# A change to a kernel

A Trainium2 kernel in raw Bass. Each change is traced through the code before it is run; then its result is given, and at the end why.

## The inputs

From the reference program:

~~~python
kernel_name = 'mk_flamingo_gated_d2_seqx_r4_c6ae40'
~~~

The reference program's inputs, by name, type and shape:

~~~text
x: float32 [16, 128, 512]
ctx_512: float32 [16, 128, 128]
g_xattn: float32 [2]
g_ffn: float32 [2]
L0_xattn_Wq: float32 [2048, 512]
L0_xattn_w_kc_q: float32 [16, 128, 384]
L0_xattn_w_kc_kv: float32 [16, 128, 128]
L0_xattn_W_qr: float32 [16, 384, 64]
L0_xattn_W_kr: float32 [16, 128, 64]
L0_xattn_Wo: float32 [512, 2048]
L0_ffn_Wr: float32 [512, 8]
L0_ffn_br: float32 [8]
L0_ffn_W1: float32 [512, 2048]
L0_ffn_b1: float32 [2048]
L0_ffn_W2: float32 [2048, 512]
L0_ffn_b2: float32 [512]
L0_ffn_A1: float32 [8, 16, 512]
L0_ffn_B1: float32 [8, 2048, 16]
L0_ffn_A2: float32 [8, 16, 2048]
L0_ffn_B2: float32 [8, 512, 16]
L1_xattn_Wq: float32 [512, 512]
L1_xattn_Wkv_expand: float32 [1024, 128]
L1_xattn_Wout: float32 [512, 512]
L1_ffn_U: float32 [8, 512, 64]
L1_ffn_V: float32 [8, 64, 512]
L1_ffn_W1: float32 [512, 512]
L1_ffn_b1: float32 [512]
L1_ffn_W2: float32 [512, 8]
L1_ffn_b2: float32 [8]
~~~

## The kernel

This version passes the check below. Parts that the changes do not touch are left out, as marked.

~~~python
from contextlib import ExitStack
import numpy as np
import concourse.bass as bass
from concourse import mybir
ALU = mybir.AluOpType
ACT = mybir.ActivationFunctionType
AX = mybir.AxisListType.X
F32 = mybir.dt.float32
FR = mybir.dt.float32r
BF16 = mybir.dt.bfloat16
U32 = mybir.dt.uint32
NT = 2048
# ... lines 13 to 17 left out
SC3 = float(1.0 / np.sqrt(np.float32(32)))
# ... lines 19 to 21 left out
    def mark(self, key):
        self.n += 1
        assert self.at.setdefault(key, self.n) == self.n, key
        return self.sem, self.by
# ... lines 26 to 34 left out
    def mark(self, key):
        return self.count.mark((self.name, key))
    def __getitem__(self, key):
        return self.count[self.name, key]
class Psum:
    def __init__(self, on_pe, banks):
        self.on_pe, self.banks = on_pe, banks
        self.place, self.before, self.last, self.reader = {}, {}, [None] * 8, {}
    def take(self, key, bank):
        self.place[key], self.before[key], self.last[bank] = bank, self.last[bank], key
        return self.banks[bank]
    def ap(self, key):
        return self.banks[self.place[key]]
# ... lines 48 to 52 left out
    def full(self, key):
        return self.on_pe["full", key]
    def drain(self, key, reader):
        self.reader[key] = reader
        return reader.mark(("read", key))
    def drained(self, key):
        return self.reader[key]["read", key] if key in self.reader else (self.on_pe.sem, 0)
class Ring:
    def __init__(self, banks):
        self.banks, self.n = banks, 0
    def next(self):
        self.n += 1
        return self.banks[(self.n - 1) % len(self.banks)]
class Nothing:
    def then_inc(self, sem, by):
        return self
class Engine:
    def __init__(self, e):
        self.e, self.had = e, {}
    def wait_ge(self, sem, n):
        if self.e is not None and self.had.get(id(sem), 0) < n:
            self.e.wait_ge(sem, n)
            self.had[id(sem)] = n
    def matmul(self, o, w, x, start, stop):
        return self.e.matmul(o, w, x, start=start, stop=stop, skip_group_check=True) if self.e else Nothing()
    def transpose(self, o, x, ident):
        return self.e.transpose(o, x, ident) if self.e else Nothing()
    def act(self, o, x, func, **kw):
        return self.e.activation(o, x, func, **kw) if self.e else Nothing()
    def copy(self, o, x):
        return self.e.tensor_copy(o, x) if self.e else Nothing()
    def tt(self, o, a, b, op):
        return self.e.tensor_tensor(out=o, in0=a, in1=b, op=op) if self.e else Nothing()
    def ts(self, o, a, s1, s2, op0, op1):
        if self.e is None:
            return Nothing()
        if op1 is None:
            return self.e.tensor_scalar(out=o, in0=a, scalar1=s1, scalar2=None, op0=op0)
        return self.e.tensor_scalar(out=o, in0=a, scalar1=s1, scalar2=s2, op0=op0, op1=op1)
# ... lines 92 to 115 left out
def build(nc, i, out):
    ctx = ExitStack()
    with ctx:
# ... lines 119 to 127 left out
        on_pe, on_act, on_dve, on_pool = (sig(n) for n in ("on_pe", "on_act", "on_dve", "on_pool"))
        ps = Psum(on_pe, [ctx.enter_context(nc.psum_tensor(f"bank{k}", [128, 512], F32)) for k in range(8)])
# ... lines 130 to 134 left out
        idb = sb("idb", [128, 128], BF16)
        mkb = sb("mkb", [128, 128], BF16)
# ... lines 137 to 141 left out
        mv = sb("mv", [128, 2, 4, 2], F32)
        ve = sb("ve", [128, 2, 4], F32)
        rstd = sb("rstd", [128, 2, 4], F32)
        st12 = ExitStack()
        MSK = sb("MSK", [128, 2, 512], F32)
# ... lines 147 to 207 left out
        Q3, K3 = MSK[:, 0, :], MSK[:, 1, :]
# ... lines 209 to 241 left out
        d_xf = [sig(f"d_xf{k}", 16) for k in range(4)]
        t_xf = [sig(f"t_xf{k}", 16) for k in range(4)]
        d_x4 = [sig(f"d_x4{k}", 16) for k in range(8)]
        t_x4 = [sig(f"t_x4{k}", 16) for k in range(8)]
# ... lines 246 to 258 stand in the diff
            xr_before[key] = held[-5] if len(held) >= 5 else None
            held.append(key)
        def after1(m):
            return (0, m + 1) if m + 1 < NM else (1, 0)
        def after2(m):
            return (1, m + 1) if m + 1 < NM else (2, 0)
        def after3(m):
            return (2, m + 1) if m + 1 < NM else (3, 0)
        for tb in range(4):
            xr_take("ln", 0, 0, tb)
        for m in range(NM):
            for tb in range(4):
                xr_take("ln", *after1(m), tb)
            for tb in range(4):
                xr_take("fin", 0, m, tb)
        for m in range(NM):
            for tb in range(4):
                xr_take("ln", *after2(m), tb)
# ... lines 277 to 279 left out
        xr_take("ln", 2, 1, 0)
        def ln3_tiles(u):
            m, g = divmod(u, 4)
            of = after3(m) if g < 3 else ((2, m + 2) if m + 2 < NM else (3, 0))
            return [(*of, tb) for tb in ((1, 2), (3,), (), (0,))[g]] if u < 15 else []
        for u in range(16):
            for tile in ln3_tiles(u):
                xr_take("ln", *tile)
            if u % 4 == 2 and u // 4 + 1 < NM:
                xr_take("cx", u // 4 + 1)
# ... lines 290 to 295 stand in the diff
            return d_xr[xr_at[key]][key]
        def xr_free(*key):
            old = xr_before[key]
            if old is None:
                return d_xr[0].sem, 0
            if old[0] == "ln":
# ... lines 302 to 353 left out
        def wo_at(u):
            m, g = divmod(u, 4)
            if g == 3 and m >= 1:
                return [(m - 1, 0)]
            if g == 0 and m >= 2:
                return [(m - 2, 1), (m - 2, 2)]
# ... lines 360 to 372 stand in the diff
                return pe.matmul(o, w[0], x[0], False, stop)
            def ln_turn(ph, m, tb, bank):
                key = "lnT", ph, m, tb
# ... lines 376 to 382 stand in the diff
            def kv_turn(m):
                k = ps.take(("kvT", m), ring4.next())
                pe.wait_ge(*ps.free(("kvT", m)))
                pe.wait_ge(*kvr_ok[m])
# ... lines 387 to 389 left out
            def prep_a(p):
                kq = sKq.rearrange("p (h c k) -> p h c k", h=2, c=3)
                wr = sWr.rearrange("p (h c r) -> p h c r", h=2, c=3)
                k = ps.take(("M", p), ring4.next())
# ... lines 394 to 400 left out
            def prep_b(p):
                wo = sWo.rearrange("p (h n) -> p h n", h=2)
                kc = sKc.rearrange("p (h d) -> p h d", h=2)
                for h in range(2):
                    k = ps.take(("G", p, h), ring4.next())
# ... lines 406 to 410 left out
                k = ps.take(("A", p), ring4.next())
# ... lines 412 to 419 left out
            def q1(u):
                m, p = divmod(u, 8)
                hi, lo = GA[p]
                k = ps.take(("q", u), ring4.next())
# ... lines 424 to 430 left out
            def k1(u):
# ... lines 432 to 434 left out
                k = ps.take(("k", u), ring4.next())
# ... lines 436 to 439 left out
            def scores1(u):
                ks = [ps.take(("s", u, j), ring4.next()) for j in range(2)]
# ... lines 442 to 445 left out
                for b in range(4):
                    s = slice(128 * b, 128 * b + 128)
                    for j in range(2):
                        ins = pe.matmul(ks[j][:, s], Q[64 * j:64 * j + 64, s], K[64 * j:64 * j + 64, s], True, True)
                        if b == 3:
                            ins.then_inc(*ps.fill(("s", u, j)))
            def turn1(u):
                for half in range(2):
                    k = ps.take(("pt", u, half), ring4.next())
# ... lines 455 to 460 left out
            def pv1(u):
# ... lines 462 to 464 left out
                for half in range(2):
                    key = "pv", u, half
                    k = ps.take(key, ring4.next())
# ... lines 468 to 476 left out
            def wo1(u, half):
                m, p = divmod(u, 8)
                for b in (2 * half, 2 * half + 1):
                    if p == 0:
                        ps.take(("acc", m, b), b)
# ... lines 482 to 492 left out
            def router_mm(m, bank):
                k = ps.take(("rl", m), bank)
# ... lines 495 to 501 left out
            def router_t1(m, bank):
                k = ps.take(("t1", m), bank)
# ... lines 504 to 508 left out
            def router_turn(m, bank):
                k = ps.take(("rt", m), bank)
# ... lines 511 to 546 left out
            for u in range(NU + 3):
# ... lines 548 to 573 left out
                if u == 31:
                    router_mm(0, ring4.next())
                    router_t1(0, ring4.next())
                if u == 32:
                    router_turn(0, ring4.next())
                if u == 33:
                    masks_a(0, [ring4.next() for _ in range(3)])
            def stA0(F):
                f = F % 16
                h1, l1 = FB[f][0], FB[f][1]
                k = ps.take(("z1", F), 6 + F % 2)
# ... lines 585 to 597 left out
            def stB(F):
                k = ps.take(("z2", F), ps.place["z1", F])
# ... lines 600 to 603 left out
            def stCu(F):
# ... lines 605 to 607 left out
                if f == 0:
                    ps.take(("u4", m), 4)
                    ps.take(("u5", m), 5)
# ... lines 611 to 618 left out
            def stCm(F, tbs):
# ... lines 620 to 622 left out
                for b in tbs:
                    s = slice(128 * b, 128 * b + 128)
                    if f == 0:
                        ps.take(("acc2", m, b), b)
# ... lines 627 to 630 left out
            def tail_mm(m):
                pe.wait_ge(*ms2_ok[m])
# ... lines 633 to 639 left out
            for F in range(NF):
# ... lines 641 to 652 left out
                elif f == 14:
# ... lines 654 to 656 left out
                    ln_turn(*after2(m), 0, 6 + F % 2)
                    stCu(F - 1)
                    ln_turn(*after2(m), 1, 6 + F % 2)
                    stCm(F - 1, range(4))
                    ln_turn(*after2(m), 2, 6 + F % 2)
                else:
                    stB(F)
                    stCu(F - 1)
                    ln_turn(*after2(m), 3, 6 + (F - 1) % 2)
# ... lines 666 to 684 left out
            def cx_turn(m):
                src = xr_ap("cx", m)
                k = ps.take(("cxT", m), ring3.next())
# ... lines 688 to 693 left out
            def v3(m):
                for b in range(4):
                    s = slice(128 * b, 128 * b + 128)
                    k = ps.take(("v3", m, b), ring3.next())
                    pe.wait_ge(*ps.free(("v3", m, b)))
# ... lines 699 to 708 stand in the diff
                for c in range(4):
# ... lines 710 to 728 stand in the diff
                    s = slice(128 * b, 128 * b + 128)
                    for j in range(4):
# ... lines 731 to 748 stand in the diff
                    pe.wait_ge(*ps.drained(("v3", m, b)))
                for b in range(4):
                    for j in range(4):
                        h = 4 * g + j
                        ins = pe.matmul(k[32 * j:32 * j + 32, 128 * b:128 * b + 128], V3[:, b, 32 * h:32 * h + 32],
                                        PT3[:, 512 * j + 128 * b:512 * j + 128 * b + 128], True, True)
                ins.then_inc(*ps.fill(("av", u)))
            def wo3(m, b):
                s = slice(128 * b, 128 * b + 128)
                OT = OT2[m % 2]
                k = ps.take(("w3", m, b), ring3.next())
                pe.wait_ge(*ps.free(("w3", m, b)))
                for g in range(4):
                    pe.wait_ge(*ps.drained(("av", 4 * m + g)))
                    pe.wait_ge(*p3_ok["O", g])
                    ins = mm3(k[:, :], (OT[:, 0, g, s], OT[:, 1, g, s]), G3[g]["O"], g == 0, g == 3)
                ins.then_inc(*ps.fill(("w3", m, b)))
            def h4(m, ebs, ring):
                for eb in ebs:
                    k = ps.take(("h4", m, eb), ring.next())
                    pe.wait_ge(*ps.free(("h4", m, eb)))
                    pe.wait_ge(*ps.drained(("lnT", 3, m, 3)))
                    pe.wait_ge(*w4_ok["E", eb])
# ... lines 772 to 775 left out
            def logits_a(m):
                k = ps.take(("lt", m), ring8.next())
# ... lines 778 to 784 left out
            def logits_b(m):
                k = ps.take(("lg", m), ring8.next())
                pe.wait_ge(*ps.free(("lg", m)))
                pe.wait_ge(*ps.drained(("lt", m)))
# ... lines 789 to 822 stand in the diff
            for b in range(1, 4):
                wo3(3, b)
            def vx4(m, tb):
                k = ps.take(("vx", m, tb), ring8.next())
                pe.wait_ge(*ps.free(("vx", m, tb)))
                pe.wait_ge(*w4_ok["V", 3])
# ... lines 829 to 832 left out
            def turn4(m, tb):
                k = ps.take(("vt", m, tb), ring8.next())
# ... lines 835 to 839 left out
            def out4(m, tb):
                k = ps.take(("o4", m, tb), ring8.next())
                pe.wait_ge(*ps.free(("o4", m, tb)))
                pe.wait_ge(*ps.drained(("vt", m, tb)))
                pe.wait_ge(*w4_ok["U", 3])
# ... lines 845 to 848 left out
            for m in range(NM):
                more = m + 1 < NM
                if m:
# ... lines 852 to 856 left out
                    if more:
                        ln_turn(3, m + 1, 0, ring8.next())
                for tb in range(5):
# ... lines 860 to 863 left out
                    if more and tb < 4 and (tb >= 1 or m == 0):
                        ln_turn(3, m + 1, tb, ring8.next())
# ... lines 866 to 869 left out
        def scalar(ac):
            def hi_of(key, o, x):
                return ac.act(o, x, ACT.Copy).then_inc(*hi_ok.mark(key))
            def xt_free(ph, m):
# ... lines 874 to 879 left out
                if ph == 2:
                    return (tl_ok["x", 3] if m == 0 else cm_ok[63] if m == 1 else ps.full(("q3", 4 * (m - 2) + 3)))
                return ps.full(("q3", 4 * (m + 2) + 3)) if m < 2 else ps.full(("vx", m - 2, 3))
            def ln_turn(ph, m, tb):
                key = "lnT", ph, m, tb
                v = xv(xt_of(ph, m))[:, 0, :, 128 * tb:128 * tb + 128]
                ac.wait_ge(*ps.full(key))
                if tb == 0:
                    ac.wait_ge(*xt_free(ph, m))
                hi_of(key, v, ps.ap(key)[:, :].rearrange("p (c t) -> p c t", c=4))
# ... lines 890 to 900 left out
            def scores1(u):
                for j in range(2):
# ... lines 903 to 908 left out
                    for b in range(4):
                        c = 512 * j + 128 * b
                        ins = ac.act(Pb[:, c:c + 128], k[:, 128 * b:128 * b + 128], ACT.Exp, bias=S[:, b:b + 1], scale=1.0,
                                     accum_out=S[:, 4 + b:5 + b])
                    ins.then_inc(*ps.drain(("s", u, j), on_act))
            def q1(u):
# ... lines 915 to 917 left out
                ac.act(Q[:, :], ps.ap(("q", u))[:, :], ACT.Copy).then_inc(*ps.drain(("q", u), on_act))
# ... lines 919 to 932 left out
            def w_hi(f):
                for half in range(2):
# ... lines 935 to 940 left out
                    ac.act(FB[f][2 * half], fl_ap[b], ACT.Copy).then_inc(*fh_ok.mark((f, half)))
            def router_mm(m):
# ... lines 943 to 945 left out
                ac.act(rbc[0:8, :], ps.ap(("rl", m))[0:8, :], ACT.Copy).then_inc(*ps.drain(("rl", m), on_act))
            def router_t1(m):
# ... lines 948 to 952 left out
                ac.act(a1b, ps.ap(("t1", m))[:, :], ACT.Copy).then_inc(*ps.drain(("t1", m), on_act))
            def router(m):
                ac.wait_ge(*rx_ok[m])
                ac.act(rt[:, :, :], rt[:, :, :], ACT.Exp).then_inc(*re_ok.mark(m))
# ... lines 957 to 963 left out
            def masks_a(m):
# ... lines 965 to 968 left out
                ac.act(rbc, ps.ap(("mS", m))[:, :], ACT.Copy).then_inc(*ps.drain(("mS", m), on_act))
# ... lines 970 to 973 left out
            def masks_c(m):
                if m:
                    ac.wait_ge(*ms2_ok[m - 1])
                else:
                    ac.wait_ge(*kvr_ok[3])
                ac.act(MSK[:, 0, :], ps.ap(("mA", m))[:, :], ACT.Copy).then_inc(*ps.drain(("mA", m), on_act))
                ac.act(MSK[:, 1, :], ps.ap(("mR", m))[:, :], ACT.Copy).then_inc(*ps.drain(("mR", m), on_act))
            ac.wait_ge(*d_g[0])
            ac.act(tg[:, :], g4[:, :], ACT.Tanh).then_inc(*c_tg.mark(0))
            for tb in range(4):
                ln_turn(0, 0, tb)
            kv_turn(0)
            prep_b(0)
            for u in range(NU + 3):
# ... lines 988 to 998 left out
                if u < NU and 3 <= p <= 6:
                    ln_turn(*after1(m), p - 3)
# ... lines 1001 to 1017 left out
            def gelu1(F):
# ... lines 1019 to 1024 left out
                ac.act(a1b, ps.ap(("z1", F))[:, :], ACT.Gelu_apprx_tanh, bias=b1c[:, f:f + 1],
                       scale=1.0).then_inc(*ps.drain(("z1", F), on_act))
            def gelu2(F):
# ... lines 1028 to 1033 left out
                ac.act(a2b, ps.ap(("z2", F))[:, :], ACT.Gelu_apprx_tanh, bias=b1c[:, f:f + 1],
                       scale=1.0).then_inc(*ps.drain(("z2", F), on_act))
# ... lines 1036 to 1041 left out
            for F in range(NF):
# ... lines 1043 to 1047 left out
                elif f == 14:
                    gelu1(F + 1)
                    for tb in range(3):
                        ln_turn(*after2(m), tb)
                else:
                    ln_turn(*after2(m), 3)
# ... lines 1054 to 1058 left out
                        masks_a(m + 1)
                    tail(m)
                    if more:
                        masks_b(m + 1)
                        gelu1(F + 1)
# ... lines 1064 to 1073 stand in the diff
                if m:
                    ac.wait_ge(*ps.full(("v3", m - 1, 3)))
                hi_of(("cxT", m), CXT[:, 0, :], ps.ap(("cxT", m))[:, :])
            def v3(m, b):
                ac.wait_ge(*ps.full(("v3", m, b)))
                ac.wait_ge(*(ps.full(("av", 4 * m - 1)) if m else ps.full(("acc2", 3, 3))))
                ac.act(V3[:, b, :], ps.ap(("v3", m, b))[:, :], ACT.Copy).then_inc(*ps.drain(("v3", m, b), on_act))
            def exp3(u, js):
                for j in js:
                    S, k = sm3[:, u % 2, j, :], ps.ap(("s3", u, j))
                    ac.wait_ge(*nb_ok["3", u, j])
                    if u >= 2:
                        ac.wait_ge(*ps.full(("pt3", u - 2, j)))
                    for b in range(4):
# ... lines 1088 to 1094 stand in the diff
                    ac.wait_ge(*ps.full(("av", u - 1)))
                ac.act(PT3[:, 512 * b:512 * b + 512], ps.ap(("pt3", u, b))[:, :],
                       ACT.Copy).then_inc(*ps.drain(("pt3", u, b), on_act))
            def av3(u):
                m, g = divmod(u, 4)
                ac.wait_ge(*ps.full(("av", u)))
                if m >= 2:
                    ac.wait_ge(*ps.full(("w3", m - 2, 3)))
                hi_of(("av", u), OT2[m % 2][:, 0, g, :], ps.ap(("av", u))[:, :])
            def h4(m, ebs):
                for eb in ebs:
                    ac.wait_ge(*ps.full(("h4", m, eb)))
                    if m:
                        ac.wait_ge(*ps.full(("lt", m - 1)))
                    else:
                        ac.wait_ge(*ps.full(("pt3", 14, 3)))
# ... lines 1111 to 1117 stand in the diff
            for u in range(18):
                m, g = divmod(u, 4)
# ... lines 1120 to 1131 stand in the diff
                    turn3(u - 2, 2)
                if values:
# ... lines 1134 to 1139 stand in the diff
                    h4(0, (0, 1) if u == 16 else (2, 3))
                if u < 16 and g:
                    for tb in tiles3(u)[g - 1]:
                        ln_turn(*after3(m), tb)
                if u < 16 and g == 3 and m + 1 < NM:
                    cx_turn(m + 1)
                if u >= 2:
                    av3(u - 2)
            def logits(m):
                ac.wait_ge(*ps.full(("lt", m)))
                ac.wait_ge(*(ps.full(("lg", m - 1)) if m else ps.full(("s3", 15, 3))))
                ac.act(LT, ps.ap(("lt", m))[:, :], ACT.Copy).then_inc(*ps.drain(("lt", m), on_act))
# ... lines 1152 to 1157 left out
            for m in range(NM):
# ... lines 1159 to 1162 left out
                if m and more:
                    ln_turn(3, m + 1, 0)
                ac.wait_ge(*al_in[m])
                ac.act(al[:, :, :], al[:, :, :], ACT.Exp).then_inc(*al_ex.mark(m))
                for tb in range(5):
                    if tb >= 1:
                        turn4(m, tb - 1)
                    if more and tb < 4 and (tb >= 1 or m == 0):
                        ln_turn(3, m + 1, tb)
        def vector(ve_):
            e = ve_
            def lo_of(key, o, x, hi):
                e.wait_ge(*hi_ok[key])
                return e.tt(o, x, hi.bitcast(F32), ALU.subtract)
            def ln_pre(ph, m, tb):
                par = (4 * ph + m) % 2
                if ph == 3 and m:
                    x = X4[:, 4 * (m % 2) + tb, :]
                    e.wait_ge(*d_x4[4 * (m % 2) + tb][m])
                else:
                    x = xr_ap("ln", ph, m, tb)
                    e.wait_ge(*xr_ld("ln", ph, m, tb))
                e.bn_stats(st6[:, tb, :], x).then_inc(*on_dve.step())
                e.wait_ge(*on_dve.now())
                e.bn_aggr(mv[:, par, tb, :], st6[:, tb, :]).then_inc(*on_dve.step())
                e.wait_ge(*on_dve.now())
                e.ts(ve[:, par, tb:tb + 1], mv[:, par, tb, 1:2], EPS, None, ALU.add, None).then_inc(*ve_ok.mark((ph, m, tb)))
            def ln_norm(ph, m, tb):
                par = (4 * ph + m) % 2
                o = xr_ap("ln", ph, m, tb)
                x = X4[:, 4 * (m % 2) + tb, :] if ph == 3 and m else o
                e.wait_ge(*rs_ok[ph, m, tb])
                if ph == 3 and m:
                    e.wait_ge(*xr_free("ln", ph, m, tb))
                e.ts(o, x, mv[:, par, tb, 0:1], rstd[:, par, tb:tb + 1], ALU.subtract,
                     ALU.mult).then_inc(*xn_ok.mark((ph, m, tb)))
            def ln_turn(ph, m, tb):
                key = "lnT", ph, m, tb
                v = xv(xt_of(ph, m))[:, :, :, 128 * tb:128 * tb + 128]
                lo_of(key, v[:, 1], ps.ap(key)[:, :].rearrange("p (c t) -> p c t", c=4), v[:, 0]).then_inc(*ps.drain(key, on_dve))
# ... lines 1203 to 1206 left out
            def prep_a(p):
# ... lines 1208 to 1210 left out
                e.copy(Msb[:, :], ps.ap(("M", p))[:, 0:128]).then_inc(*ps.drain(("M", p), on_dve))
# ... lines 1212 to 1217 left out
            def scores1(u):
                for j in range(2):
# ... lines 1220 to 1226 left out
                    e.ts(S[:, 0:4], S[:, 0:4], -1.0, None, ALU.mult, None).then_inc(*nb_ok.mark((u, j)))
# ... lines 1228 to 1231 left out
            def k1(u):
# ... lines 1233 to 1235 left out
                e.copy(K[:, :], ps.ap(("k", u))[:, :]).then_inc(*ps.drain(("k", u), on_dve))
# ... lines 1237 to 1246 left out
            def final1(m, b):
                o = xr_ap("fin", 0, m, b)
                e.wait_ge(*xr_ld("fin", 0, m, b))
                e.wait_ge(*ps.full(("acc", m, b)))
                e.wait_ge(*c_tg[0])
                e.stt(o, ps.banks[b][:, :], tg[:, 0:1], o, ALU.mult, ALU.add).then_inc(*ps.drain(("acc", m, b), on_dve))
            def router_turn(m):
# ... lines 1254 to 1257 left out
                e.tt(rt[:, :, :], ps.ap(("rt", m))[:, 0:32].rearrange("p (t e) -> p t e", t=4),
                     brb[:, :].unsqueeze(1).to_broadcast([128, 4, 8]), ALU.add).then_inc(*ps.drain(("rt", m), on_dve))
            def router(m):
                par = m % 2
# ... lines 1262 to 1269 left out
                e.tt(rt[:, :, :], rt[:, :, :], bc(S(0), 8), ALU.subtract).then_inc(*rx_ok.mark(m))
                e.wait_ge(*re_ok[m])
# ... lines 1272 to 1303 left out
                e.tt(mB, mB, mA, ALU.subtract).then_inc(*ms_ok.mark(m))
# ... lines 1305 to 1307 left out
            def masks_a(m):
# ... lines 1309 to 1312 left out
                e.tt(a2b, ps.ap(("mA", m))[:, :], a1b, ALU.mult).then_inc(*xA_ok.mark(m))
# ... lines 1314 to 1316 left out
                e.tt(a2b, ps.ap(("mB", m))[:, :], a1b, ALU.mult).then_inc(*ps.drain(("mB", m), on_dve))
# ... lines 1318 to 1328 left out
            for u in range(NU + 3):
                m, p = divmod(u, 8)
                if u < NU and 3 <= p <= 6:
                    ln_norm(*after1(m), p - 3)
# ... lines 1333 to 1347 left out
                if u < NU and 3 <= p <= 6:
                    ln_turn(*after1(m), p - 3)
                if u < NU and 2 <= p <= 5:
                    ln_pre(*after1(m), p - 2)
# ... lines 1352 to 1365 left out
            def split1(F):
# ... lines 1367 to 1376 left out
                e.copy(H[0], a1b).then_inc(*on_dve.step())
                e.wait_ge(*on_dve.now())
                e.tt(H[1], a1b, H[0].bitcast(F32), ALU.subtract).then_inc(*on_dve.step())
            def split2(F):
                H = AHf[F % 2]
                e.wait_ge(*ps.drained(("z2", F)))
                e.copy(H[2], a2b).then_inc(*on_dve.step())
                e.wait_ge(*on_dve.now())
                e.tt(H[3], a2b, H[2].bitcast(F32), ALU.subtract).then_inc(*s2_ok.mark(F))
            def mix(F):
# ... lines 1387 to 1389 left out
                e.tt(a2b, a2b, rbc, ALU.mult).then_inc(*on_dve.step())
# ... lines 1391 to 1393 left out
                e.copy(H[4], a2b).then_inc(*on_dve.step())
                e.wait_ge(*on_dve.now())
                e.tt(H[5], a2b, H[4].bitcast(F32), ALU.subtract).then_inc(*s3_ok.mark(F))
            def tail_x(m):
                for tb in range(4):
                    o = xr_ap("tail", 1, m, tb)
                    e.wait_ge(*xr_ld("tail", 1, m, tb))
                    e.stt(o, b2b, w12c[:, m % 2, tb:tb + 1], o, ALU.mult, ALU.add).then_inc(*tl_ok2.mark((m, tb)))
            def tail_a(m):
                e.wait_ge(*ps.full(("u4", m)))
                e.wait_ge(*ps.drained(("mA", m)))
                e.tt(MSK[:, 0, :], MSK[:, 0, :], ps.banks[4][:, :], ALU.mult).then_inc(*ps.drain(("u4", m), on_dve))
                e.wait_ge(*ps.full(("u5", m)))
                e.wait_ge(*ps.drained(("mR", m)))
                e.tt(MSK[:, 1, :], MSK[:, 1, :], ps.banks[5][:, :], ALU.mult).then_inc(*ps.drain(("u5", m), on_dve))
            def tail_b(m):
# ... lines 1410 to 1412 left out
                lo_of(("tail", m), AHf[1][1], MSK[:, 0, :], AHf[1][0]).then_inc(*ms2_ok.mark(m))
            def tail_out(m):
                for tb in range(4):
                    o = xr_ap("tail", 1, m, tb)
                    e.wait_ge(*tl_ok2[m, tb])
                    e.wait_ge(*ps.full(("acc2", m, tb)))
                    e.stt(o, ps.banks[tb][:, :], w1c[:, m % 2, tb:tb + 1], o, ALU.mult,
                          ALU.add).then_inc(*ps.drain(("acc2", m, tb), on_dve))
            for F in range(NF):
                m, f = divmod(F, 16)
                more = m + 1 < NM
                if 10 <= f <= 13:
                    ln_pre(*after2(m), f - 10)
                if 11 <= f <= 14:
                    ln_norm(*after2(m), f - 11)
                split1(F)
                split2(F)
                if f == 15:
                    ln_turn(*after2(m), 3)
# ... lines 1432 to 1434 left out
                if f == 14:
                    for tb in range(3):
                        ln_turn(*after2(m), tb)
# ... lines 1438 to 1451 left out
            def v3(m):
                for b in (0, 2):
                    e.wait_ge(*ps.full(("v3", m, b)))
                    e.wait_ge(*(ps.full(("av", 4 * m - 1)) if m else ps.full(("acc2", 3, 3))))
                    e.copy(V3[:, b, :], ps.ap(("v3", m, b))[:, :]).then_inc(*ps.drain(("v3", m, b), on_dve))
            def k3(u):
# ... lines 1458 to 1463 stand in the diff
                    e.wait_ge(*nm3_ok[u - 2, j])
                e.minus_max(sm3[:, u % 2, j, 0:4], ps.ap(("s3", u, j))[:, :].rearrange("p (h l) -> p h l", h=4)).then_inc(
# ... lines 1466 to 1472 stand in the diff
                if u:
                    e.wait_ge(*ps.full(("av", u - 1)))
                e.copy(PT3[:, 512 * b:512 * b + 512], ps.ap(("pt3", u, b))[:, :]).then_inc(*ps.drain(("pt3", u, b), on_dve))
            def av3(u):
                m, g = divmod(u, 4)
                OT = OT2[m % 2]
                lo_of(("av", u), OT[:, 1, g, :], ps.ap(("av", u))[:, :], OT[:, 0, g, :]).then_inc(*ps.drain(("av", u), on_dve))
            def final3(m, b):
                e.wait_ge(*d_xf[b][m])
                e.wait_ge(*ps.full(("w3", m, b)))
                e.stt(XF[:, b, :], ps.ap(("w3", m, b))[:, :], tg[:, 2:3], XF[:, b, :], ALU.mult,
                      ALU.add).then_inc(*ps.drain(("w3", m, b), on_dve))
            cx_turn(0)
            k3(0)
            tail_out(NM - 1)
            v3(0)
            for u in range(18):
                m, g = divmod(u, 4)
# ... lines 1491 to 1503 stand in the diff
                    final3(*block)
                if u >= 2:
                    turn3(u - 2, 0)
                    turn3(u - 2, 1)
                if 1 <= u <= 16:
                    inverse(u - 1, 2)
                if 1 < u < 16:
                    k3(u)
                if 1 < u < 16 and g < 3:
                    for tb in tiles3(u)[g]:
                        ln_pre(*after3(m), tb)
                if u < 16 and g:
                    for tb in tiles3(u)[g - 1]:
                        ln_turn(*after3(m), tb)
                if u < 16 and g == 3 and m + 1 < NM:
# ... lines 1519 to 1532 stand in the diff
                    return on_dve.now()
                e.wait_ge(*ps.full(("lg", m)))
                e.wait_ge(*d_c4[3])
                e.tt(al[:, :, :], ps.ap(("lg", m))[:, 0:32].rearrange("p (t k) -> p t k", t=4),
                     b24[:, :].unsqueeze(1).to_broadcast([128, 4, 8]), ALU.add).then_inc(*ps.drain(("lg", m), on_dve))
# ... lines 1538 to 1540 left out
                e.tt(al[:, :, :], al[:, :, :], bc(s4[:, 0, :], 8), ALU.subtract).then_inc(*al_in.mark(m))
                e.wait_ge(*al_ex[m])
# ... lines 1543 to 1546 left out
                a = chain(e.tt(al[:, :, :], al[:, :, :], bc(s4[:, 1, :], 8), ALU.mult))
                return a
            def vx4(m, tb, a):
# ... lines 1550 to 1553 left out
                e.wait_ge(*(ps.full(("vt", (t - 2) // 4, (t - 2) % 4)) if t >= 2 else ps.full(("pt3", 15, 3))))
                e.tt(VX[:, tb % 2, :].rearrange("p (k r) -> p k r", k=8), ps.ap(key)[:, :].rearrange("p (k r) -> p k r", k=8),
                     bc(al[:, tb, :], 64), ALU.mult).then_inc(*ps.drain(key, on_dve))
# ... lines 1557 to 1559 left out
            def out4(m, tb):
# ... lines 1561 to 1563 left out
                e.stt(X4[:, n, :], ps.ap(("o4", m, tb))[:, :], tg[:, 3:4], X4[:, n, :], ALU.mult,
# ... lines 1565 to 1569 left out
            for m in range(NM):
                more = m + 1 < NM
                if more and m:
                    ln_pre(3, m + 1, 0)
                    ln_pre(3, m + 1, 1)
                    ln_norm(3, m + 1, 0)
                    ln_norm(3, m + 1, 1)
                if m:
# ... lines 1578 to 1580 left out
                    if more:
                        ln_turn(3, m + 1, 0)
                if m == 0:
                    ln_pre(3, 1, 0)
                    ln_pre(3, 1, 1)
                for tb in range(5):
                    if more and tb < 4 and (tb >= 2 or m == 0):
                        ln_norm(3, m + 1, tb)
# ... lines 1589 to 1592 left out
                    if more and tb < 4 and (tb >= 1 or m == 0):
                        ln_turn(3, m + 1, tb)
                    if more and tb < 2:
                        ln_pre(3, m + 1, tb + 2)
# ... lines 1597 to 1600 left out
        def gpsimd(e):
            def rstd_of(ph, m, tb):
                par = (4 * ph + m) % 2
                e.wait_ge(*ve_ok[ph, m, tb])
                e.wait_ge(*c_mh[0])
                e.tt(rstd[:, par, tb:tb + 1], ve[:, par, tb:tb + 1], mhalf[:, 0:1], ALU.pow).then_inc(*rs_ok.mark((ph, m, tb)))
            def split(hi, lo, x):
                e.copy(hi, x).then_inc(*on_pool.step())
                e.wait_ge(*on_pool.now())
                return e.tt(lo, x, hi.bitcast(F32), ALU.subtract)
            def kv_rope(m):
                cb = cs[:, 0, :].unsqueeze(1).to_broadcast([128, 4, 128])
                sl = cs[:, 1, 0:64].unsqueeze(1).to_broadcast([128, 4, 64])
                sr = cs[:, 1, 64:128].unsqueeze(1).to_broadcast([128, 4, 64])
# ... lines 1615 to 1619 left out
                e.tt(kvr[:, :, :], kvc[:, :, :], cb, ALU.mult).then_inc(*on_pool.step())
                if m:
                    e.wait_ge(*kvr_ok[m - 1])
                e.tt(tB[:, :, 0:64], kvc[:, :, 64:128], sl, ALU.mult).then_inc(*on_pool.step())
                e.tt(tB[:, :, 64:128], kvc[:, :, 0:64], sr, ALU.mult).then_inc(*kvc_rd.mark(m))
                e.wait_ge(*on_pool.now())
# ... lines 1626 to 1632 left out
            def norm1(u):
                for j in range(2):
                    v = Pb[:, 512 * j:512 * j + 512].rearrange("p (h l) -> p h l", h=4)
                    e.wait_ge(*rc_ok[u, j])
                    e.tt(v, v, bc(sm[:, j, 4:8], 128), ALU.mult).then_inc(*nm_ok.mark((u, j)))
            def router_weights():
                e.wait_ge(*d_sel[0])
                e.copy(SEL[0:24, :, :].rearrange("p a n -> p (a n)"), slots[2][0:24, :]).then_inc(*c_sel.mark(0))
# ... lines 1641 to 1646 left out
            def w_split(f, by_act):
                for half in range(2):
                    b = fl_buf[f, half]
                    hi, lo = FB[f][2 * half], FB[f][2 * half + 1]
                    if by_act:
                        e.wait_ge(*fh_ok[f, half])
                        e.tt(lo, fl_ap[b], hi.bitcast(F32), ALU.subtract).then_inc(*f_ok.mark((f, half)))
# ... lines 1654 to 1692 left out
            for F in range(NF):
# ... lines 1694 to 1696 left out
                for n in pc_step.get(F, ()):
# ... lines 1698 to 1700 left out
                    split(*dst, slots[n % 2][:, 0:w]).then_inc(*p3_ok.mark((kind, g)))
# ... lines 1702 to 1707 left out
            for n in pc_rest:
                kind, g, _, w, dst, last = pieces[n]
                e.wait_ge(*d_slot[n % 2]["p3", n])
                e.wait_ge(*cm_ok[48 + last])
                split(*dst, slots[n % 2][:, 0:w]).then_inc(*p3_ok.mark((kind, g)))
            def norm3(u, j):
# ... lines 1714 to 1719 stand in the diff
                if kind == "U":
                    e.wait_ge(*ps.full(("w3", 2, 3)))
                split(hi, lo, slots[n % 6]).then_inc(*w4_ok.mark((kind, c)))
            for u in range(18):
                m, g = divmod(u, 4)
                if 1 <= u <= 16:
                    for j in range(4):
                        norm3(u - 1, j)
# ... lines 1728 to 1736 stand in the diff
            for n in range(8, 12):
                w4_split(n)
            for m in range(NM - 1):
                for tb in range(4):
                    rstd_of(3, m + 1, tb)
        def sync(e):
            def ln_load(ph, m, tb):
                e.wait_ge(*xr_free("ln", ph, m, tb))
                if ph:
                    e.wait_ge(*stored(ph, m, tb))
                e.dma(xr_ap("ln", ph, m, tb), rows(ph, m, tb)).then_inc(*d_xr[xr_at["ln", ph, m, tb]].mark(("ln", ph, m, tb)))
            def x_load(kind, ph, m, tb):
# ... lines 1749 to 1752 left out
                e.dma(xr_ap(*key), rows(ph, m, tb)).then_inc(*d_xr[xr_at[key]].mark(key))
            def x_store(kind, ph, m, tb, acc):
                key = kind, ph, m, tb
                e.wait_ge(*ps.drained(acc))
                e.dma(rows(ph + 1, m, tb), xr_ap(*key)).then_inc(*t_xr[xr_at[key]].mark(key))
# ... lines 1758 to 1795 left out
            e.dma(idb[:, :], i["identb"]).then_inc(*d_id.mark(1))
            e.dma(mkb[:, :], i["maskb"]).then_inc(*d_id.mark(2))
# ... lines 1798 to 1841 left out
            for F in range(NF):
# ... lines 1843 to 1845 left out
                for n in pc_step.get(F, ()):
                    e.wait_ge(*(p3_ok[pieces[n - 2][0:2]] if n >= 2 else f_ok[f_last[n]]))
# ... lines 1848 to 1860 left out
            for n in pc_rest:
                e.wait_ge(*p3_ok[pieces[n - 2][0:2]])
# ... lines 1863 to 1867 left out
            def x4_load(m):
                for tb in range(4):
                    n = 4 * (m % 2) + tb
                    e.wait_ge(*(t_x4[n][m - 2] if m >= 2 else ps.full(("av", 15))))
# ... lines 1872 to 1891 left out
            for u in range(18):
# ... lines 1893 to 1897 left out
                for n in w4_step.get(u, ()):
                    if n >= 6:
                        e.wait_ge(*w4_ok[w4[n - 6][0:2]])
                    elif n < 2:
                        e.wait_ge(*p3_ok[pieces[12 if n == 0 else 11][0:2]])
# ... lines 1903 to 1948 left out
        ps.last = [None] * 8
# ... lines 1950 to 2033 left out
~~~

## The check

Each version is built for the chip and then run in the instruction-level simulator with its race detector on. The run must end, and the outputs must be finite and agree with the reference within bounds. A version can fail by a data race, a semaphore race, a deadlock, NaN or inf, wrong values, a read of memory that it has not written, or a refusal by the build. The simulator fills memory that was never written with NaN and refuses most reads of bytes that still belong to an earlier tile.

## Change 1, to the kernel above

~~~diff
--- before.py
+++ after.py
@@ -246,13 +246,13 @@
         def kinds(count, names):
             return [Part(count, n) for n in names.split()]
         wo_ok, cu_ok, cm_ok, tl_ok = kinds(on_pe, "wo_ok cu_ok cm_ok tl_ok")
-        c_tg, hi_ok, fh_ok, re_ok, al_ex = kinds(on_act, "c_tg hi_ok fh_ok re_ok al_ex")
+        c_tg, hi_ok, fh_ok, re_ok, al_ex, ex_ok = kinds(on_act, "c_tg hi_ok fh_ok re_ok al_ex ex_ok")
         ve_ok, xn_ok, nb_ok, rc_ok, rx_ok, ms_ok = kinds(on_dve, "ve_ok xn_ok nb_ok rc_ok rx_ok ms_ok")
         xA_ok, TA_ok, TB_ok, s2_ok, s3_ok, t_ok = kinds(on_dve, "xA_ok TA_ok TB_ok s2_ok s3_ok t_ok")
         ms2_ok, tl_ok2, tl_sum, al_in = kinds(on_dve, "ms2_ok tl_ok2 tl_sum al_in")
         c_mh, c_sel, rs_ok, kvc_rd, kvr_ok, kvl_ok = kinds(on_pool, "c_mh c_sel rs_ok kvc_rd kvr_ok kvl_ok")
         wkr_ok, nm_ok, f_ok, wab_ok, ba_ok = kinds(on_pool, "wkr_ok nm_ok f_ok wab_ok ba_ok")
-        p3_ok, w4_ok, nm3_ok = kinds(on_pool, "p3_ok w4_ok nm3_ok")
+        p3_ok, w4_ok, nm3_ok, xp_ok = kinds(on_pool, "p3_ok w4_ok nm3_ok xp_ok")
         xr_at, xr_before, held = {}, {}, []
         def xr_take(*key):
             xr_at[key] = len(held) % 5
@@ -290,6 +290,7 @@
         for m in range(1, NM):
             for tb in range(4):
                 xr_take("ln", 3, m, tb)
+        normed_by_pool = ((2, 1), (2, 2), (2, 3), (3, 0))
         def xr_ap(*key):
             return XR[:, xr_at[key], :]
         def xr_ld(*key):
@@ -360,13 +361,24 @@
             if g == 1 and m >= 2:
                 return [(m - 2, 3)]
             return []
+        def banks3(u):
+            return (4, 5, 6, 7) if u == 1 else (0, 1, 2, 3)
+        def seeded(u):
+            return 7 <= u < 16 and u % 4 != 2
+        def by_vector(u):
+            return (0,) if u % 4 == 1 else (0, 1)
+        mask3 = mkb[:, :].unsqueeze(1).to_broadcast([128, 4, 128])
+        def blocks3(k):
+            return k[:, :].rearrange("p (b l) -> p b l", b=4)
+        def exps_over(u, j):
+            return ex_ok["3", u, j] if seeded(u + 1) else ps.drained(("s3", u, j))
         def h3(t, c):
             return t[:, 512 * c:512 * c + 512]
         def tiles3(u):
             return ((0,), (1, 2), (3,)) if u >= 4 else ((), (0, 1, 2), (3,))
         def tensor(pe):
             ring4, ring8 = Ring((4, 5, 6, 7)), Ring((6, 7, 4, 5, 0, 1, 2, 3))
-            ring3 = Ring((6, 7, 4, 5))
+            ring3, ring2 = Ring((6, 7, 4, 5)), Ring((0, 1, 2, 3, 0, 1, 4, 5, 6, 7))
             def mm3(o, w, x, start, stop):
                 pe.matmul(o, w[1], x[0], start, False)
                 pe.matmul(o, w[0], x[1], False, False)
@@ -376,7 +388,7 @@
                 k = ps.take(key, bank)
                 src = xr_ap("ln", ph, m, tb)
                 pe.wait_ge(*ps.free(key))
-                pe.wait_ge(*xn_ok[ph, m, tb])
+                pe.wait_ge(*(xp_ok if (ph, m) in normed_by_pool else xn_ok)[ph, m, tb])
                 for c in range(4):
                     ins = pe.transpose(k[:, 128 * c:128 * c + 128], src[:, 128 * c:128 * c + 128], ident[:, :])
                 ins.then_inc(*ps.fill(key))
@@ -699,10 +711,10 @@
                     pe.wait_ge(*ps.drained(("cxT", m)))
                     pe.wait_ge(*p3_ok["V", 0])
                     mm3(k[:, :], (CXT[:, 0, s], CXT[:, 1, s]), WV, True, True).then_inc(*ps.fill(("v3", m, b)))
-            def q3(u):
+            def q3(u, ring):
                 m, g = divmod(u, 4)
                 hi, lo = G3[g]["Q"]
-                k = ps.take(("q3", u), ring3.next())
+                k = ps.take(("q3", u), ring.next())
                 pe.wait_ge(*ps.free(("q3", u)))
                 pe.wait_ge(*ps.drained(("lnT", 2, m, 3)))
                 pe.wait_ge(*p3_ok["K", g])
@@ -710,19 +722,19 @@
                     s = slice(128 * c, 128 * c + 128)
                     ins = mm3(k[:, :], (hi[:, s], lo[:, s]), xh(xt_of(2, m), c), c == 0, c == 3)
                 ins.then_inc(*ps.fill(("q3", u)))
-            def k3(u):
+            def k3(u, ring):
                 m, g = divmod(u, 4)
-                k = ps.take(("k3", u), ring3.next())
+                k = ps.take(("k3", u), ring.next())
                 pe.wait_ge(*ps.free(("k3", u)))
                 pe.wait_ge(*ps.drained(("cxT", m)))
                 pe.wait_ge(*p3_ok["K", g])
                 mm3(k[:, :], G3[g]["K"], (CXT[:, 0, :], CXT[:, 1, :]), True, True).then_inc(*ps.fill(("k3", u)))
             def scores3(u):
-                ks = [ps.take(("s3", u, j), j) for j in range(4)]
+                ks = [ps.take(("s3", u, j), banks3(u)[j]) for j in range(4)]
                 for j in range(4):
                     pe.wait_ge(*ps.free(("s3", u, j)))
-                    pe.matmul(ks[j][:, :].rearrange("p (b l) -> p b l", b=4), idb[:, :],
-                              mkb[:, :].unsqueeze(1).to_broadcast([128, 4, 128]), True, False)
+                    if not seeded(u):
+                        pe.matmul(blocks3(ks[j]), idb[:, :], mask3, True, False)
                 pe.wait_ge(*ps.drained(("q3", u)))
                 pe.wait_ge(*ps.drained(("k3", u)))
                 for b in range(4):
@@ -731,18 +743,18 @@
                         ins = pe.matmul(ks[j][:, s], Q3[32 * j:32 * j + 32, s], K3[32 * j:32 * j + 32, s], False, True)
                         if b == 3:
                             ins.then_inc(*ps.fill(("s3", u, j)))
-            def turn3(u):
+            def turn3(u, ring):
                 for b in range(4):
-                    k = ps.take(("pt3", u, b), ring3.next())
+                    k = ps.take(("pt3", u, b), ring.next())
                     pe.wait_ge(*ps.free(("pt3", u, b)))
                     pe.wait_ge(*nm3_ok[u, b])
                     for n in range(4):
                         s = slice(512 * b + 128 * n, 512 * b + 128 * n + 128)
                         ins = pe.transpose(k[:, 128 * n:128 * n + 128], P3[:, u % 2, s], ident[:, :])
                     ins.then_inc(*ps.fill(("pt3", u, b)))
-            def av3(u):
+            def av3(u, ring):
                 m, g = divmod(u, 4)
-                k = ps.take(("av", u), ring3.next())
+                k = ps.take(("av", u), ring.next())
                 pe.wait_ge(*ps.free(("av", u)))
                 for b in range(4):
                     pe.wait_ge(*ps.drained(("pt3", u, b)))
@@ -789,34 +801,35 @@
                 for tb in range(4):
                     ins = pe.matmul(k[:, 8 * tb:8 * tb + 8], LT[:, 128 * tb:128 * tb + 128], sel4[:, :], True, True)
                 ins.then_inc(*ps.fill(("lg", m)))
-            q3(0)
+            q3(0, ring3)
             cx_turn(0)
             tail_mm(NM - 1)
-            k3(0)
+            k3(0, ring3)
             v3(0)
             for u in range(18):
                 m, g = divmod(u, 4)
+                ring = ring2 if u == 2 else ring3
                 if 1 <= u <= 16:
                     scores3(u - 1)
                 if 1 <= u < 16:
-                    q3(u)
+                    q3(u, ring)
                 if u > 4 and g == 2:
                     v3(m)
                 for block in wo_at(u):
                     wo3(*block)
                 if u >= 2:
-                    turn3(u - 2)
+                    turn3(u - 2, ring)
                 if 0 < u < 16:
-                    k3(u)
+                    k3(u, ring)
                 if u >= 16:
                     h4(0, (0, 1) if u == 16 else (2, 3), ring3)
                 if u < 16 and g:
                     for tb in tiles3(u)[g - 1]:
-                        ln_turn(*after3(m), tb, ring3.next())
+                        ln_turn(*after3(m), tb, ring.next())
                 if u < 16 and g == 3 and m + 1 < NM:
                     cx_turn(m + 1)
                 if u >= 2:
-                    av3(u - 2)
+                    av3(u - 2, ring)
             logits_a(0)
             wo3(3, 0)
             logits_b(0)
@@ -1064,10 +1077,10 @@
                         masks_c(m + 1)
                 if 1 <= F < 8:
                     w_hi(F + 8)
-            def q3_out(u):
-                ac.wait_ge(*ps.full(("q3", u)))
-                ac.wait_ge(*(ps.full(("s3", u - 1, 3)) if u else ms2_ok[3]))
-                ac.act(Q3[:, :], ps.ap(("q3", u))[:, :], ACT.Copy, scale=SC3).then_inc(*ps.drain(("q3", u), on_act))
+            def q3_first():
+                ac.wait_ge(*ps.full(("q3", 0)))
+                ac.wait_ge(*ms2_ok[3])
+                ac.act(Q3[:, :], ps.ap(("q3", 0))[:, :], ACT.Copy, scale=SC3).then_inc(*ps.drain(("q3", 0), on_act))
             def cx_turn(m):
                 ac.wait_ge(*ps.full(("cxT", m)))
                 ac.wait_ge(*(ps.full(("k3", 4 * m - 1)) if m else cm_ok[63]))
@@ -1088,7 +1101,10 @@
                         c = 512 * j + 128 * b
                         ins = ac.act(P3[:, u % 2, c:c + 128], k[:, 128 * b:128 * b + 128], ACT.Exp, bias=S[:, b:b + 1],
                                      scale=1.0, accum_out=S[:, 4 + b:5 + b])
-                    ins.then_inc(*ps.drain(("s3", u, j), on_act))
+                    ins.then_inc(*(ex_ok.mark(("3", u, j)) if seeded(u + 1) else ps.drain(("s3", u, j), on_act)))
+            def seed3(u, j):
+                ac.wait_ge(*ex_ok["3", u - 1, j])
+                ac.act(blocks3(ps.ap(("s3", u - 1, j))), mask3, ACT.Copy).then_inc(*ps.drain(("s3", u - 1, j), on_act))
             def turn3(u, b):
                 ac.wait_ge(*ps.full(("pt3", u, b)))
                 if u:
@@ -1111,7 +1127,7 @@
                         ac.wait_ge(*d_c4[3])
                     ac.act(H4[:, eb, :], ps.ap(("h4", m, eb))[:, :], ACT.Relu, bias=b14[:, eb:eb + 1],
                            scale=1.0).then_inc(*ps.drain(("h4", m, eb), on_act))
-            q3_out(0)
+            q3_first()
             cx_turn(0)
             v3(0, 1)
             v3(0, 3)
@@ -1120,12 +1136,13 @@
                 project, values = bool(wo_at(u)), u > 4 and g == 2
                 if 1 <= u <= 16:
                     exp3(u - 1, (0, 1))
-                if 1 <= u < 16:
-                    q3_out(u)
                 if values:
                     v3(m, 1)
                 if 1 <= u <= 16:
                     exp3(u - 1, (2, 3) if project else (2,))
+                if seeded(u):
+                    for j in range(len(by_vector(u)), 3):
+                        seed3(u, j)
                 if values:
                     v3(m, 3)
                 if u >= 2:
@@ -1134,6 +1151,8 @@
                     exp3(u - 1, (3,))
                 if u >= 2:
                     turn3(u - 2, 3)
+                if seeded(u):
+                    seed3(u, 3)
                 if 1 <= u <= 16 and not project and not values:
                     exp3(u - 1, (3,))
                 if u >= 16:
@@ -1458,6 +1477,13 @@
                 e.wait_ge(*ps.full(("k3", u)))
                 e.wait_ge(*(ps.full(("s3", u - 1, 3)) if u else ms2_ok[3]))
                 e.copy(K3[:, :], ps.ap(("k3", u))[:, :]).then_inc(*ps.drain(("k3", u), on_dve))
+            def q3_out(u):
+                e.wait_ge(*ps.full(("q3", u)))
+                e.wait_ge(*ps.full(("s3", u - 1, 3)))
+                e.ts(Q3[:, :], ps.ap(("q3", u))[:, :], SC3, None, ALU.mult, None).then_inc(*ps.drain(("q3", u), on_dve))
+            def seed3(u, j):
+                e.wait_ge(*ex_ok["3", u - 1, j])
+                e.copy(blocks3(ps.ap(("s3", u - 1, j))), mask3).then_inc(*ps.drain(("s3", u - 1, j), on_dve))
             def largest(u, j):
                 e.wait_ge(*ps.full(("s3", u, j)))
                 if u >= 2:
@@ -1466,7 +1492,7 @@
                     *nb_ok.mark(("3", u, j)))
             def inverse(u, j):
                 S = sm3[:, u % 2, j, :]
-                e.wait_ge(*ps.drained(("s3", u, j)))
+                e.wait_ge(*exps_over(u, j))
                 e.recip(S[:, 4:8], S[:, 4:8]).then_inc(*rc_ok.mark(("3", u, j)))
             def turn3(u, b):
                 e.wait_ge(*ps.full(("pt3", u, b)))
@@ -1491,13 +1517,18 @@
                 if 1 <= u <= 16:
                     for j in range(4):
                         largest(u - 1, j)
-                    if u == 1:
-                        k3(1)
+                if 1 <= u < 16:
+                    q3_out(u)
+                if u == 1:
+                    k3(1)
+                if u >= 3:
+                    av3(u - 3)
+                if 1 <= u <= 16:
                     inverse(u - 1, 0)
                     inverse(u - 1, 1)
-                if u == 2:
-                    for tb in range(3):
-                        ln_norm(2, 1, tb)
+                if seeded(u):
+                    for j in by_vector(u):
+                        seed3(u, j)
                 if u > 4 and g == 2:
                     v3(m)
                 for block in wo_at(u):
@@ -1519,14 +1550,10 @@
                     cx_turn(m + 1)
                 if 1 <= u <= 16:
                     inverse(u - 1, 3)
-                if u >= 2:
-                    av3(u - 2)
-                if u < 16 and g < 3:
+                if u == 1:
                     for tb in tiles3(u)[g]:
-                        if u == 1:
-                            ln_pre(2, 1, tb)
-                        else:
-                            ln_norm(*after3(m), tb)
+                        ln_pre(2, 1, tb)
+            av3(15)
             def logits(m):
                 def chain(ins):
                     ins.then_inc(*on_dve.step())
@@ -1714,6 +1741,12 @@
                 v = P3[:, u % 2, 512 * j:512 * j + 512].rearrange("p (h l) -> p h l", h=4)
                 e.wait_ge(*rc_ok["3", u, j])
                 e.tt(v, v, bc(sm3[:, u % 2, j, 4:8], 128), ALU.mult).then_inc(*nm3_ok.mark((u, j)))
+            def ln_norm(ph, m, tb):
+                par = (4 * ph + m) % 2
+                o = xr_ap("ln", ph, m, tb)
+                e.wait_ge(*rs_ok[ph, m, tb])
+                e.ts(o, o, mv[:, par, tb, 0:1], rstd[:, par, tb:tb + 1], ALU.subtract,
+                     ALU.mult).then_inc(*xp_ok.mark((ph, m, tb)))
             def w4_split(n):
                 kind, c, hi, lo, _ = w4[n]
                 e.wait_ge(*d_slot[n % 6]["w4", n])
@@ -1728,9 +1761,13 @@
                 if 1 < u < 16 and g < 3:
                     for tb in tiles3(u)[g]:
                         rstd_of(*after3(m), tb)
+                    for tb in tiles3(u)[g]:
+                        ln_norm(*after3(m), tb)
                 if u == 1:
                     for tb in tiles3(u)[g]:
                         rstd_of(2, 1, tb)
+                    for tb in tiles3(u)[g]:
+                        ln_norm(2, 1, tb)
                 for n in w4_step.get(u, ()):
                     if w4[n][0] != "U":
                         w4_split(n)
~~~

### Trace

1. The diff, in order.
 - New counters `ex_ok` (ACT) and `xp_ok` (Pool).
 - `normed_by_pool` lists four (phase, m) pairs.
 - Helpers `banks3`, `seeded`, `by_vector`, `mask3`, `blocks3`, `exps_over`. New `ring2 = Ring((0,1,2,3,0,1,4,5,6,7))`.
 - PE `ln_turn` waits on `xp_ok` for the listed pairs.
 - PE `q3`, `k3`, `turn3`, `av3` take a ring. `scores3(1)` moves to banks 4..7, and seeded turns drop the mask matmul.
 - PE trip 2 uses `ring2`, every other trip `ring3`.
 - ACT loses `q3_out(u)` for u >= 1. `exp3` marks `ex_ok` when the next turn is seeded, and `seed3` writes the mask into PSUM.
 - DVE gains `q3_out` and `seed3`. `av3` moves to `av3(u - 3)`, one trip later, after `q3_out(u)`. LN normalisation leaves DVE.
 - Pool gains `ln_norm`.

2. Seeded banks: do the written bits make `start=False` add? `seeded(u)` holds for 7, 8, 9, 11, 12, 13, 15. `scores3(6)` opens banks 0..3 with `pe.matmul(blocks3(ks[j]), idb, mask3, True, False)`, 512 columns on 128 partitions, so every bit is set. The Trainium skill's PSUM page says that ACT/DVE writes leave those bits alone and that a matmul without `first_mm` adds where they are set. Between trips 7 and 16 the scores are the only users of banks 0..3, since `ring3` holds 6, 7, 4, 5. Turns 10 and 14 open again with the mask matmul. The seeded value survives and is added to.

3. Does a seed on ACT wait for an exponential that ACT issues later? `seed3(u, 3)` stands ahead of the final `exp3(u - 1, (3,))`, which runs only if `not project and not values`. `wo_at` is non-empty for g = 3 with m >= 1 and for g = 0 or 1 with m >= 2. That covers 7, 8, 9, 11, 12, 13 and 15, so `exp3(u - 1, (2, 3))` always comes first. Seeds split as DVE 0,1 / ACT 2,3, or for u % 4 == 1 DVE 0 / ACT 1,2,3; each bank is seeded once. The drain of `("s3", u-1, j)` is then marked by the seed, which `ps.free(("s3", u, j))` awaits. No fault here.

4. Operands. `mkb` is bf16 in SBUF and the seed output is fp32 in PSUM, legal for ACT and DVE. The Pool `ln_norm` touches only XR, `mv` and `rstd` in SBUF. It waits `rs_ok`, which follows `ve_ok`, so `mv` is complete, and PE waits `xp_ok`. The producer is closed.

5. `ring3` position on PE. Calls before the loop: `q3(0)` 6, `cx_turn(0)` 7, `k3(0)` 4, `v3(0)` 5, 6, 7, 4. Trip 0 takes none. Trip 1: `scores3(0)` on banks 0..3, `q3(1)` 5, `k3(1)` 6; `tiles3(1)[0]` is `()`, so no LN turn. Nine calls have been made, so the next `ring3` bank is index 9 % 4 = 1, which is 7. No printed line of the earlier phase uses `ring3`; the z banks there are written as `6 + F % 2`.

6. Trip 2. `scores3(1)` takes 4, 5, 6, 7. From `ring2`: `q3(2)` 0, `turn3(0)` 1, 2, 3, 0, `k3(2)` 1, LN turns tb 0, 1, 2 on 4, 5, 6, `av3(0)` 7. That is exactly ten calls. Drains: bank 0 from `s3(0,0)` by exp; `pt3(0,3)` on bank 0 needs `q3(2)` drained, which DVE does early in trip 2; `k3(2)` on bank 1 needs `pt3(0,0)`, drained by DVE `turn3(0, 0)` before its own `k3(2)`; 4..7 by `exp3(1, ..)`. Trip 2 completes on PE, with `("av", 0)` left as the last holder of bank 7.

7. Trip 3 on PE: `scores3(2)` takes 0..3, whose holders `pt3(0,3)`, `k3(2)`, `pt3(0,1)`, `pt3(0,2)` are all drained in trip 2. Then `q3(3, ring3)` does `ps.take(("q3", 3), 7)`, so `before` is `("av", 0)`, and `pe.wait_ge(*ps.free(("q3", 3)))`. The body of `free` is left out; from `before`, `drained` and its use it stands for the drain of the previous holder.

8. Who drains `("av", 0)`, and when? Only DVE: `lo_of(("av", u), ...).then_inc(*ps.drain(("av", u), on_dve))`. The old code ran `av3(0)` at the end of trip 2. The new code has, in trip 3:
 `if 1 <= u < 16: q3_out(u)`
 then `if u >= 3: av3(u - 3)`.
 `q3_out(3)` begins with `e.wait_ge(*ps.full(("q3", 3)))`. That fill is the last matmul of PE `q3(3)`, which is behind the wait of step 7. DVE runs in order, so `av3(0)` is behind `q3_out(3)`. The `on_dve` value PE needs lies beyond everything DVE can post before `q3_out(3)`. PE waits for DVE `av3(0)`, DVE waits for PE `q3(3)`: a cycle.

9. Could another bank be meant? Step 5 depends on one take in `cx_turn` and one per b in `v3`; both printed take lines show that, and the readers use a single `ps.ap` each. `tail_mm` is partly left out, but its shown role adds into the held accumulators. Any other offset would give a bank held by an LN turn, drained by DVE in trip 2. Bank 7 alone closes the cycle, and the count gives 7.

10. Is a later trip alike? Trip 3 would call: `q3(3)` 7, `turn3(1)` 4, 5, 6, 7, `k3(3)` 4, LN 5, `cx` 6, `av(1)` 7. Trip 4's `q3(4)` takes 4, held by `k3(3)`, drained in trip 3. With plain `ring3`, `av` sits one call back and its bank is not the next. Only the return from `ring2` puts `av` directly under `q3`.

11. Weighing: seeding, mask bits and Pool normalisation close. The wait cycle at trip 3 does not depend on schedule, and no race was found ahead of it. The forecast is a deadlock with PE at `q3(3)` and DVE at `q3_out(3)`; the residue of doubt is the left-out lines that could shift `ring3`.

Verdict before the run: it deadlocks (chance of passing: 14 in 100).

### Result

The version deadlocked.

~~~text
DeadlockException: Deadlock detected!
simulate(): machine quiescent with 75 timeline(s) still parked — deadlock:
  core 0 I-10808: parked on SemWait { wait: SyncWait { sync_type: semaphore, id: 100, ant_name: Some("on_pe"), wait_mode: sem_ge_imm, wait_value: Some(744), wait_reg: None }, receive_overhead_ns: 7 }
  core 0 I-13026: parked on SemWait { wait: SyncWait { sync_type: semaphore, id: 100, ant_name: Some("on_pe"), wait_mode: sem_ge_imm, wait_value: Some(747), wait_reg: None }, receive_overhead_ns: 8 }
[cut]
~~~

## Trying a fix

Step 8 found it. The parked waits on_pe 744 and 747 stand three fills apart, as do q3(3), awaited by DVE q3_out(3), and pt3(1,2), likely awaited by ACT turn3(1, 2). The listing is cut before PE. DVE must drain av(u - 3) before q3_out(u).

~~~diff
--- before.py
+++ after.py
@@ -1518,10 +1518,10 @@
                     for j in range(4):
                         largest(u - 1, j)
+                if u >= 3:
+                    av3(u - 3)
                 if 1 <= u < 16:
                     q3_out(u)
                 if u == 1:
                     k3(1)
-                if u >= 3:
-                    av3(u - 3)
                 if 1 <= u <= 16:
                     inverse(u - 1, 0)
~~~

In trip 3 DVE av3(0) needs only the PE fill and the ACT copy from the end of trip 2, so bank 7 drains before q3_out(3) waits. Neither needs PE work of the new trip. The order holds whatever offset ring3 has, and no count or bank changes. The seeded banks and the Pool normalisation, which run only afterwards, could still hide a second fault, but their waits trace as closed. Chance of passing: 85 in 100.

The patched version passed the check.

The run confirms that draining `("av", 0)` ahead of `q3_out(3)` cures the deadlock; it does not test the bank count, and no chip ran it. The price is that `q3_out(u)` stands behind `av3(u - 3)` in trips 3 to 15. "DVE must drain" is too strong: only u = 3 closes the cycle, and another order of `ring2`'s last entries could also keep `("av", 0)` out of the bank that `q3(3)` takes. "No count" is too wide: it holds for the ring calls, but the drains of `av3(u - 3)` and `q3_out(u)` swap places in the count of `on_dve`. "Which run only afterwards" is false for Pool: `ln_norm(2, 1, tb)` stands under `if u == 1`.

## Why change 1 failed

The code decides this: `q3(u)` on PE may fill a bank only once its former holder is drained, so that drain may not stand behind a DVE wait for the same fill. Before the change `q3_out(u)` ran on ACT, and DVE ran `av3(0)` at the end of trip 2.

A chip would hang as well: the waits can never be satisfied, the first kernel-level cause that the Trainium skill's "Debugging Trainium Hangs" lists.

The trace in hindsight. The forecast was right. Step 8 decided it, using the bank counts of steps 5 and 6; recounted from the printed lines, nine `ring3` calls, ten `ring2` calls and bank 7 all hold.

Step 1 is false in "LN normalisation leaves DVE": DVE keeps `ln_norm(*after1(m), p - 3)`, `ln_norm(*after2(m), f - 11)` and `ln_norm(3, m + 1, tb)`. Only the four pairs of `normed_by_pool` move to Pool.

Step 7 rested on the left-out body of `free`, and steps 5 and 9 on partly hidden functions. The deadlock, and its removal by running `av3(u - 3)` ahead of `q3_out(u)`, support the reading of `free` and the cycle. Together they show that the fill of `q3(3)` stood behind the drain of `("av", 0)`, so the two share a bank; that it is bank 7 comes from the count of the ring calls. The passing run alone would not show the sharing, because the new order works for any bank of `ring3`. The patched version keeps the seeds and the Pool normalisation, so the check found no fault in what steps 2 to 4 closed.

To carry over. When a change moves a PSUM drain behind another wait on the same engine, or changes the order in which banks are taken, count the ring calls up to the producer that the wait needs, across any switch of rings. Check that neither that producer nor anything its engine must do before it needs the drain that stands behind the wait.
